# A change to a kernel

A Trainium2 kernel in raw Bass. Each change is traced through the code before it is run; then its result is given, and at the end why.

## The inputs

From the reference program:

~~~python
kernel_name = 'mk_adj_preln_d4_adj_r2_5cfa3b'
~~~

The reference program's inputs, by name, type and shape:

~~~text
x: float32 [8, 1024, 128]
adj: int32 [8, 1024, 1024]
L0_gnn_W: float32 [256, 128]
L0_gnn_b: float32 [128]
L1_gnn_W: float32 [128, 128]
L1_gnn_a: float32 [256, 1]
L2_gnn_W: float32 [128, 128]
L2_gnn_a: float32 [256, 1]
L3_gnn_Wq: float32 [128, 128]
L3_gnn_bq: float32 [128]
L3_gnn_Wk: float32 [128, 128]
L3_gnn_bk: float32 [128]
L3_gnn_Wv: float32 [128, 128]
L3_gnn_bv: float32 [128]
L3_gnn_Wo: float32 [128, 128]
L3_gnn_bo: float32 [128]
~~~

## The kernel

This version passes the check below. Parts that the changes do not touch are left out, as marked.

~~~python
import concourse.bass as bass
from concourse import mybir
# ... lines 3 to 8 stand in the diff
ACT = mybir.ActivationFunctionType
AX = mybir.AxisListType.X
B, N, C = 8, 1024, 128
P = 128
T = N // P
# ... lines 14 to 20 stand in the diff
HUGE = 3e38
ALPHA = (0.0, 0.2)
TERMS = ((0, 0), (0, 1), (0, 2), (1, 0), (1, 1), (2, 0))
KQ = D * len(TERMS)
# ... lines 25 to 31 stand in the diff
LN_STEPS = 5 + 3 * NEWTON + 1
def apart(eng):
    eng.nop(nofuse=True)
class Count:
    def __init__(self, sem, per):
        self.sem, self.per = sem, per
    def of(self, g, n):
        return g * self.per + n
    def before(self, g, n):
        return g * self.per + (n - self.per)
def not_first(g):
    return not isinstance(g, int) or g > 0
class Chain:
    def __init__(self, count, g, n=0):
        self.sem, self.count, self.g, self.n = count.sem, count, g, n
    def next(self):
        self.n += 1
        assert self.n <= self.count.per
        return self.count.of(self.g, self.n)
def build(nc, x, adj, W0, b0, W1, a1, W2, a2, Wq, bq, Wk, bk, Wv, bv, Wo, bo, out):
    ctx = ExitStack()
    with ctx:
        def sb(name, shape, dt=F32):
            return ctx.enter_context(nc.sbuf_tensor(name, shape, dt))
        def sem(name):
            return ctx.enter_context(nc.semaphore(name))
        def count(name, per):
            return Count(sem(name), per)
        ident = sb("ident", [P, P])
# ... lines 61 to 67 stand in the diff
        wadd = [sb("wadd1", [P, C + 2]), sb("wadd2", [P, C + 2])]
# ... lines 69 to 76 left out
        xA = sb("xA", [P, T, C])
# ... lines 78 to 84 stand in the diff
        agg = sb("agg", [P, 2, C])
# ... lines 86 to 88 left out
        outT = sb("outT", [P, 2, N])
        xn = outT[:, 0, :].rearrange("p (t c) -> p t c", t=T)
# ... lines 91 to 97 stand in the diff
        erow = sb("erow", [1, N])
# ... lines 99 to 103 left out
        c3row = sb("c3row", [3, N], BF16)
# ... lines 105 to 108 left out
        stackq = U1[:, 0:H * N // 2].bitcast(BF16).rearrange("p (h n) -> p h n", h=H)
        stackk = U1[:, H * N // 2:H * N].bitcast(BF16).rearrange("p (h n) -> p h n", h=H)
# ... lines 111 to 118 left out
        qk = U2[:, 0:2 * N].rearrange("p (b n) -> p b n", b=2)
        qkr = U2[:, 2 * N:4 * N].rearrange("p (b n) -> p b n", b=2)
        PT3 = U2[:, :].rearrange("p (b h n) -> p b h n", b=2, h=GH)
        att = U2[:, 0:N]
# ... lines 123 to 129 stand in the diff
        rdh = sb("rdh", [P, 2, T, GH])
        ps = ctx.enter_context(nc.psum_tensor("ps", [P, 8, HALF], F32))
        hscr = nc.dram_tensor("hscr", (N + 1, C), F32).ap()
        def banks(b):
            return ps[:, b:b + 2, :].rearrange("p b n -> p (b n)")
        def bankb(b):
            return ps[:, b, :].bitcast(BF16)
        ABANK = 7
        OUTB = 4
        MXB = 5
# ... lines 140 to 142 left out
        s_setdve = sem("s_setdve")
        s_setact = sem("s_setact")
        s_zero = sem("s_zero")
        s_ready = sem("s_ready")
        x_loaded = count("x_loaded", 16)
        adjk_loaded = [count("adjk0", 16 * T // 2), count("adjk1", 16 * T // 2)]
        keys_made = count("keys_made", T)
# ... lines 150 to 156 left out
        rows_used = count("rows_used", T)
# ... lines 158 to 168 stand in the diff
        hT_full = count("hT_full", 3)
# ... lines 170 to 186 left out
        pv_full = count("pv_full", 2 * len(ADD_TILES))
# ... lines 188 to 195 left out
        qk_act = count("qk_act", 6)
        qk_dve = count("qk_dve", 4)
        stacked = [count(f"stacked{h}", 16 * STACK_DMAS) for h in range(H)]
# ... lines 199 to 205 stand in the diff
        p_ready = count("p_ready", 2 * 2 * T * 2)
        pv3_done = count("pv3_done", 2 * 2 * T)
        out_evac = count("out_evac", 2 * 2)
# ... lines 209 to 214 left out
        xo_ready = count("xo_ready", 1)
# ... lines 216 to 226 stand in the diff
            col = lambda v: v.rearrange("(n a) -> n a", a=1)
# ... lines 228 to 254 left out
            def load_stacks(g):
                for h in range(H):
                    for side, stack in ((0, stackq), (1, stackk)):
                        if h == 0 and side == 0:
                            sp.wait_ge(pv_full.sem, pv_full.of(g, 2 * len(ADD_TILES)))
                            sp.wait_ge(qk_act.sem, qk_act.of(g, 6))
                            sp.wait_ge(qk_dve.sem, qk_dve.of(g, 4))
# ... lines 262 to 267 stand in the diff
                        sp.wait_ge(mb_made.sem, mb_made.of(g, t - 1))
                    elif not_first(g):
                        sp.wait_ge(mb_made.sem, mb_made.before(g, T - 1 + t))
                    sp.dma_start(adjm[:, t % 2, :], adj[g, t * P:(t + 1) * P, :]).then_inc(adjm_loaded[t % 2].sem, 16)
# ... lines 272 to 286 stand in the diff
            graphs(sp, both, first, last)
        @block.gpsimd
# ... lines 289 to 295 stand in the diff
            pool.wait_ge(s_zero, 16)
            def gather(g):
                for t in range(T):
# ... lines 299 to 303 left out
                    elif not_first(g):
                        pool.wait_ge(rows_used.sem, rows_used.before(g, T - 1 + t))
                    apart(pool)
                    for k in range(S):
                        pool.indirect_dma_start(
# ... lines 309 to 326 stand in the diff
            dve.wait_ge(s_setdve, 3)
            dve.wait_ge(s_setpe, 1)
            V.tensor_copy(wT[:, :, :], ps[:, 0, :].rearrange("p (t n) -> p t n", t=4))
            V.tensor_copy(wtmp[:, :, :], ps[:, 1, 0:2 * P].rearrange("p (t n) -> p t n", t=2)).then_inc(s_setdve, 1)
            dve.wait_ge(s_setdve, 4)
# ... lines 332 to 372 left out
            def norm_A(g):
                dve.wait_ge(x_loaded.sem, x_loaded.of(g, 16))
                if not_first(g):
                    dve.wait_ge(h_stored.sem, h_stored.before(g, 16))
                if not_first(g):
                    dve.wait_ge(hTA_full.sem, hTA_full.before(g, 2))
                ch = Chain(ch_lnA, g)
# ... lines 380 to 406 stand in the diff
                if t >= 2:
                    dve.wait_ge(aggT_full.sem, aggT_full.of(g, t - 1))
                else:
                    if not_first(g):
# ... lines 411 to 413 left out
            def finish_rows(g, t):
                dve.wait_ge(l0_full.sem, l0_full.of(g, t + 1))
                V.scalar_tensor_tensor(out=xA[:, t, :], in0=ps[:, ABANK, P:2 * P], scalar=0.0, in1=x0[:, t, :],
                                       op0=ALU.max, op1=ALU.add).then_inc(abank_dve.sem, 1)
            def reduce_step(g, t):
# ... lines 419 to 426 stand in the diff
                    dve.wait_ge(erow_full.sem, erow_full.before(g, 1))
                V.tensor_scalar(ecol[:, :], vals[:, :, 0], 0.0, None, ALU.is_equal).then_inc(ch.sem, 1)
                dve.wait_ge(ch.sem, ch.next())
                V.tensor_scalar(nancol[:, :], ecol[:, :], HUGE, HUGE, ALU.mult, ALU.mult).then_inc(ch.sem, 1)
                dve.wait_ge(ch.sem, ch.next())
# ... lines 432 to 438 stand in the diff
                    dve.wait_ge(abank_dve.sem, abank_dve.of(g, T))
                    if not_first(g):
                        dve.wait_ge(hT_full.sem, hT_full.before(g, 3))
                else:
                    dve.wait_ge(x_ready.sem, x_ready.of(g, l))
                    dve.wait_ge(hT_full.sem, hT_full.of(g, l))
                layernorm(ch, xA if l == 0 else xB, xn, lnB).then_inc(ch.sem, 1)
                dve.wait_ge(ch.sem, ch.next())
            def add_cols(g, l):
                dve.wait_ge(proj_act.sem, proj_act.of(g, l + 1))
                ch = Chain(ch_c, g, CH_C * l)
                V.tensor_scalar(dcs[:, 0, :], haug[:, :, C], 1.0 - ALPHA[l], None, ALU.mult)
                V.tensor_scalar(dcs[:, 1, :], haug[:, :, C], ALPHA[l], None, ALU.mult).then_inc(ch.sem, 1)
                dve.wait_ge(ch.sem, ch.next())
            def add_max(g, l):
# ... lines 454 to 482 left out
            def add_logits(g, l):
                dve.wait_ge(ns_ready.sem, ns_ready.of(g, l + 1))
                for jt in range(T):
                    n = l * T + jt
                    dve.wait_ge(bias_full.sem, bias_full.of(g, n + 1))
                    if n >= 2:
                        dve.wait_ge(pt_ready.sem, pt_ready.of(g, n - 1))
                    V.scalar_tensor_tensor(out=Z[:, jt % 2, :], in0=NS, scalar=dcs[:, 0, jt:jt + 1],
                                           in1=banks(2 * (jt % 2)), op0=ALU.max, op1=ALU.add).then_inc(z_ready.sem, 1)
            def add_out(g, l):
# ... lines 493 to 522 left out
            def qkv(g):
# ... lines 524 to 529 left out
                dve.wait_ge(qk_act.sem, qk_act.of(g, 2))
                V.tensor_tensor(qkr[:, 0, :], qk[:, 0, :], parts[:, 0, 0, :], ALU.subtract).then_inc(qk_dve.sem, 1)
                dve.wait_ge(qk_act.sem, qk_act.of(g, 4))
                V.tensor_tensor(qkr[:, 1, :], qk[:, 1, :], parts[:, 1, 0, :], ALU.subtract).then_inc(qk_dve.sem, 1)
# ... lines 534 to 543 stand in the diff
                        for n in range(2):
# ... lines 545 to 548 left out
                            apart(dve)
                            V.tensor_tensor_reduce(
# ... lines 551 to 556 stand in the diff
                V.tensor_tensor(neg, mxp[:, 0, :, :], mxp[:, 1, :, :], ALU.max).then_inc(ch.sem, 1)
                dve.wait_ge(ch.sem, ch.next())
                V.tensor_scalar(m3[:, :, :, 0], neg, -1.0, None, ALU.mult).then_inc(ch.sem, 1)
                dve.wait_ge(ch.sem, ch.next())
# ... lines 561 to 576 left out
            def last_residual(g):
# ... lines 578 to 581 left out
                last.then_inc(xo_ready.sem, 1)
            def stage_B(g, a):
                def beside(what, *args):
                    if a is not None:
# ... lines 586 to 614 stand in the diff
            def first(g):
                norm_A(g)
                for t in range(T):
# ... lines 618 to 625 stand in the diff
            act.wait_ge(s_setdve, 6)
            def evac_hA(g):
                for n in range(2):
                    act.wait_ge(hTA_full.sem, hTA_full.of(g, n + 1))
                    if n == 0:
                        if not_first(g):
                            act.wait_ge(l0_full.sem, l0_full.before(g, T))
                    A.activation(hTA[:, n * HALF:(n + 1) * HALF], ps[:, ABANK, :], ACT.Copy).then_inc(abank_act.sem, 1)
            def evac_agg(g, t):
                act.wait_ge(aggT_full.sem, aggT_full.of(g, t + 1))
# ... lines 636 to 653 stand in the diff
            def add_evac(g, l):
                act.wait_ge(proj_full.sem, proj_full.of(g, l + 1))
                for n, (t0, t1) in enumerate(ADD_TILES):
                    m = t1 - t0
                    last = A.activation(haug[:, t0:t1, 0:C + 2], ps[:, 2 + n, 0:m * (C + 2)].rearrange(
                        "p (t c) -> p t c", t=m), ACT.Copy)
                last.then_inc(proj_act.sem, 1)
                act.wait_ge(ns_full.sem, ns_full.of(g, l + 1))
                if l == 0:
                    if not_first(g):
                        act.wait_ge(o_stored.sem, o_stored.before(g, 16))
                A.activation(NS, banks(0), ACT.Copy).then_inc(ns_ready.sem, 1)
            def add_exp(g, l):
                for jt in range(T):
                    n = l * T + jt
                    act.wait_ge(z_ready.sem, z_ready.of(g, n + 1))
                    kw = dict(bias=dcs[:, 1, jt:jt + 1]) if l else {}
                    A.activation(PT[:, jt, :], Z[:, jt % 2, :], ACT.Exp, **kw).then_inc(pt_ready.sem, 1)
                act.wait_ge(cs_full.sem, cs_full.of(g, l + 1))
                A.activation(colsum[:, :], ps[0:1, 3, 0:AW], ACT.Copy).then_inc(cs_ready.sem, 1)
                if l == 0:
                    act.wait_ge(ym_ready.sem, ym_ready.of(g, 1))
                    A.activation(ye, ym, ACT.Exp).then_inc(ye_ready.sem, 1)
            def qk_evac(g):
# ... lines 678 to 686 left out
                for n in range(2):
                    act.wait_ge(qk_dve.sem, qk_dve.of(g, n + 1))
                    A.activation(parts[:, n, 1, :], qkr[:, n, :], ACT.Copy).then_inc(qk_act.sem, 1)
            def max_rows(g, grp):
                act.wait_ge(m3_full.sem, m3_full.of(g, grp + 1))
# ... lines 692 to 740 stand in the diff
            pe.wait_ge(s_wload, 16 * LOADS)
            pe.wait_ge(s_setdve, 3)
            for n in range(4):
                pe.transpose(ps[:, 0, n * P:(n + 1) * P], wnat[:, n, :], ident[:, :])
# ... lines 745 to 752 left out
            def trans_hA(g):
                pe.wait_ge(hA_ready.sem, hA_ready.of(g, 1))
                for n in range(2):
                    if n == 0:
                        if not_first(g):
                            pe.wait_ge(abank_dve.sem, abank_dve.before(g, T))
                    else:
                        pe.wait_ge(abank_act.sem, abank_act.of(g, 1))
# ... lines 761 to 799 stand in the diff
                    pe.wait_ge(z_ready.sem, z_ready.of(g, 2 * T))
                for t in range(T):
                    last = pe.transpose(ps[:, t // 4, (t % 4) * P:(t % 4 + 1) * P], xn[:, t, :], ident[:, :])
                last.then_inc(hT_full.sem, 1)
            def add_proj(g, l):
# ... lines 805 to 808 left out
                for n, (t0, t1) in enumerate(ADD_TILES):
                    for t in range(t0, t1):
                        o = ps[:, 2 + n, (t - t0) * (C + 2):(t - t0 + 1) * (C + 2)]
                        last = M(o, hT[:, t * P:(t + 1) * P], wadd[l][:, :], start=True, stop=True)
                last.then_inc(proj_full.sem, 1)
# ... lines 814 to 823 stand in the diff
                last.then_inc(c3_full.sem, 1)
# ... lines 825 to 827 left out
                for jt in range(T):
                    if jt >= 2:
# ... lines 830 to 837 stand in the diff
                for jt in range(T):
                    last = M(ps[0:1, 3, 0:AW], ones[:, 0:1], haug[:, jt, :], start=(jt == 0), stop=(jt == T - 1))
# ... lines 840 to 863 left out
            def scores_max(g, h, t):
# ... lines 865 to 870 left out
                for n in range(2):
# ... lines 872 to 874 left out
# ... lines 875 to 919 stand in the diff
                    if grp == 0:
                        pe.wait_ge(p_ready.sem, p_ready.of(g, 2 * 2 * T * 2))
                    for t in range(T):
                        last = pe.transpose(ps[:, 2 * grp + t // 4, (t % 4) * P:(t % 4 + 1) * P],
# ... lines 924 to 932 left out
                for t in range(T):
                    o = ps[:, t // 4, (t % 4) * P:(t % 4 + 1) * P]
# ... lines 935 to 975 stand in the diff
# ... lines 976 to 980 left out
    for name in _INS:
        a = np.ascontiguousarray(inputs[name])
        arrays[f"in_{name}"] = a
        args.append(nc.dram_tensor(f"in_{name}", a.shape, mybir.dt.from_np(a.dtype), kind="ExternalInput").ap())
    args.append(nc.dram_tensor("out_x", (B, N, C), F32, kind="ExternalOutput").ap())
    build(nc, *args)
    return run_bass_kernel_spmd(nc, [arrays], core_ids=[0]).results[0]["out_x"]
~~~

## The check

Each version is built for the chip and then run in the instruction-level simulator with its race detector on. The run must end, and the outputs must be finite and agree with the reference within bounds. A version can fail by a data race, a semaphore race, a deadlock, NaN or inf, wrong values, a read of memory that it has not written, or a refusal by the build. The simulator fills memory that was never written with NaN and refuses most reads of bytes that still belong to an earlier tile.

## Change 1, to the kernel above

~~~diff
--- before.py
+++ after.py
@@ -3,6 +3,7 @@
 from contextlib import ExitStack
 F32 = mybir.dt.float32
 BF16 = mybir.dt.bfloat16
+FP8 = mybir.dt.float8e4
 I32 = mybir.dt.int32
 U32 = mybir.dt.uint32
 ALU = mybir.AluOpType
@@ -14,7 +15,11 @@
 HALF = N // 2
 S = 25
 ROUNDS = (S + 7) // 8
+WB = 4
+NW = N // WB
+TK = 4 + 6 + 2 * (2 * ROUNDS - 1)
 H, D = 8, C // 8
+VW = D + 1
 GH = 4
 EPS = 1e-5
 BIG = 2.0 ** 100
@@ -25,7 +30,8 @@
 KS = KQ + 3
 AW = C + 3
 ADD_TILES = ((0, 3), (3, 6), (6, 8))
-STACK_DMAS = 2 * len(TERMS)
+STACK_DMAS = 2 * len(TERMS) + 1
+LATE = 10
 NEWTON = 3
 LOADS = 16
 CH_C = 1 + 6
@@ -61,7 +67,10 @@
         identb = sb("identb", [P, P], BF16)
         ones = sb("ones", [P, P])
         onesb = sb("onesb", [P, P], BF16)
-        revj = sb("revj", [P, N])
+        wbase = sb("wbase", [P, NW])
+        wbit = sb("wbit", [P, 2, WB], I32)
+        identbig = sb("identbig", [P, P], BF16)
+        ones3 = sb("ones3", [3, N], BF16)
         zrow = sb("zrow", [1, C])
         w0 = sb("w0", [P, 2, C])
         b0r = sb("b0r", [1, C])
@@ -78,7 +87,12 @@
         hA = sb("hA", [P, T, C])
         hTA = sb("hTA", [P, N])
         adjk = sb("adjk", [P, 2, N], I32)
-        key = sb("key", [P, N])
+        word = sb("word", [P, NW])
+        key = sb("key", [P, NW])
+        wtop = sb("wtop", [P, 8 * ROUNDS])
+        wint = sb("wint", [P, 2, 8 * ROUNDS], I32)
+        bits = sb("bits", [P, 2, 8 * ROUNDS * WB], I32)
+        key2 = sb("key2", [P, 8 * ROUNDS * WB])
         vals = sb("vals", [P, T, 8 * ROUNDS])
         idx = sb("idx", [P, T, S], U32)
         rows = sb("rows", [P, 2, S * C])
@@ -91,7 +105,7 @@
         hT = outT[:, 1, :]
         adjm = sb("adjm", [P, 2, N], I32)
         mb = sb("mb", [P, T, N], BF16)
-        mbT = sb("mbT", [P, T, N], BF16)
+        mT = sb("mT", [P, 2, T, N], FP8)
         junk = sb("junk", [P, 2, N], BF16)
         ecol = sb("ecol", [P, T])
         nancol = sb("nancol", [P, T])
@@ -123,7 +137,7 @@
         attT = U2[:, N:2 * N]
         xo = U2[:, 2 * N:3 * N].rearrange("p (t c) -> p t c", t=T)
         parts = sb("parts", [P, 2, 3, N], BF16)
-        vaug = sb("vaug", [P, T, H, 32])
+        vaug = sb("vaug", [P, T, H, VW])
         mxp = sb("mxp", [P, 2, GH, T])
         mneg = sb("mneg", [P, 3, GH, T])
         m3 = sb("m3", [P, GH, T, 4], BF16)
@@ -158,11 +172,11 @@
         aggT_full = count("aggT_full", T)
         l0_full = count("l0_full", T)
         ch_lnA = count("ch_lnA", LN_STEPS)
-        ch_tk = count("ch_tk", T * (2 * ROUNDS - 1))
+        ch_tk = count("ch_tk", T * TK)
         adjm_loaded = [count("adjm0", 16 * T // 2), count("adjm1", 16 * T // 2)]
         mb_made = count("mb_made", T)
-        mbT_full = count("mbT_full", T)
-        mbT_made = count("mbT_made", T)
+        mT_full = count("mT_full", T)
+        mT_made = count("mT_made", T)
         erow_full = count("erow_full", 1)
         erow_ready = count("erow_ready", 1)
         ch_mb = count("ch_mb", 3)
@@ -199,7 +213,7 @@
         mx_full = count("mx_full", H * 2 * T)
         mx_used = count("mx_used", H * 2 * T)
         ch_m = count("ch_m", 2 * 4)
-        m_ready = count("m_ready", 3)
+        m_ready = count("m_ready", 2)
         m3_full = count("m3_full", 2)
         m3_ready = count("m3_ready", H)
         st_full = count("st_full", 2 * 2 * T * 2)
@@ -216,11 +230,12 @@
         o_stored = count("o_stored", 16)
         block = ctx.enter_context(nc.Block())
         def graphs(eng, both, first, last):
-            first(0)
-            both(0)
-            with eng.Fori(1, B - 1) as g:
-                both(g)
-            last(B - 1)
+            first(0, 0)
+            both(0, 0)
+            with eng.Fori(1, B - 2, 2) as g:
+                both(g, 1)
+                both(g + 1, 0)
+            last(B - 1, (B - 1) % 2)
         @block.sync
         def _(sp):
             row = lambda v: v.rearrange("(a n) -> a n", a=1)
@@ -262,6 +277,7 @@
                         for n, term in enumerate(TERMS):
                             sp.dma_start(stack[n * D:(n + 1) * D, h, :],
                                          parts[h * D:(h + 1) * D, side, term[side], :]).then_inc(stacked[h].sem, 16)
+                    sp.dma_start(stackk[KQ:KS, h, :], ones3[:, :]).then_inc(stacked[h].sem, 16)
             def load_M(g):
                 for t in range(T):
                     if t >= 2:
@@ -272,15 +288,15 @@
             def store(g):
                 sp.wait_ge(xo_ready.sem, xo_ready.of(g, 1))
                 sp.dma_start(out[g, :, :].rearrange("(t p) c -> p t c", p=P), xo).then_inc(o_stored.sem, 16)
-            def first(g):
+            def first(g, par):
                 load_A(g)
                 load_M(g)
-            def both(g):
+            def both(g, par):
                 load_A(g + 1)
                 load_stacks(g)
+                load_M(g + 1)
                 store(g)
-                load_M(g + 1)
-            def last(g):
+            def last(g, par):
                 load_stacks(g)
                 store(g)
                 sp.wait_ge(o_stored.sem, 16 * B)
@@ -289,7 +305,7 @@
         def _(pool):
             pool.memset(ident[:, :], 0.0).then_inc(s_ready, 1)
             pool.memset(zrow[:, :], 0.0).then_inc(s_const, 1)
-            pool.iota(revj[:, :].bitcast(I32), pattern=[[-1, N]], base=N, channel_multiplier=0).then_inc(s_ready, 1)
+            pool.iota(wbase[:, :].bitcast(I32), pattern=[[-2 ** WB, NW]], base=2 ** WB * NW, channel_multiplier=0).then_inc(s_ready, 1)
             pool.wait_ge(s_ready, 2)
             pool.affine_select(out=ident[:, :], in_=ident[:, :], compare_op=ALU.not_equal, fill=1.0,
                                base=0, pattern=[[-1, P]], channel_multiplier=1).then_inc(s_ready, 1)
@@ -309,18 +325,24 @@
                             out=rows[:, t % 2, k * C:(k + 1) * C], out_offset=None, in_=hscr[:, :],
                             in_offset=bass.IndirectOffsetOnAxis(ap=idx[:, t, k:k + 1], axis=0),
                         ).then_inc(gathered[t % 2].sem, 16)
-            graphs(pool, lambda g: gather(g + 1), gather, lambda g: None)
+            graphs(pool, lambda g, par: gather(g + 1), lambda g, par: gather(g), lambda g, par: None)
         @block.vector
         def _(dve):
             V = dve
             V.memset(ones[:, :], 1.0)
             V.memset(haug[:, :, :], 1.0)
             V.memset(vaug[:, :, :, :], 1.0)
+            V.memset(ones3[:, :], 1.0)
+            V.memset(ps[:, OUTB, :], 0.0)
+            for b in range(WB):
+                V.memset(wbit[:, 0, b:b + 1], WB - 1 - b)
+                V.memset(wbit[:, 1, b:b + 1], b)
             V.memset(onesb[:, :], 1.0).then_inc(s_setdve, 1)
             dve.wait_ge(s_setdve, 1)
             dve.wait_ge(s_ready, 3)
             V.tensor_copy(identb[:, :], ident[:, :])
-            V.tensor_copy(revj[:, :], revj[:, :].bitcast(I32)).then_inc(s_setdve, 1)
+            V.tensor_scalar(identbig[:, :], ident[:, :], BIG, None, ALU.mult)
+            V.tensor_copy(wbase[:, :], wbase[:, :].bitcast(I32)).then_inc(s_setdve, 1)
             dve.wait_ge(s_setdve, 2)
             dve.wait_ge(s_wload, 16 * LOADS)
             V.tensor_scalar(bqk[:, 0:1], bqk[:, 0:1], 0.25, None, ALU.mult).then_inc(s_setdve, 1)
@@ -380,27 +402,53 @@
                 layernorm(ch, x0, hA, lnA).then_inc(ch.sem, 1)
                 dve.wait_ge(ch.sem, ch.next())
                 V.tensor_scalar(hA[:, :, :], hA[:, :, :], 0.0, None, ALU.max).then_inc(hA_ready.sem, 1)
+            def eight_by_eight(ch, top, keys):
+                for r in range(ROUNDS):
+                    V.max(top[:, 8 * r:8 * r + 8], keys).then_inc(ch.sem, 1)
+                    dve.wait_ge(ch.sem, ch.next())
+                    apart(dve)
+                    if r < ROUNDS - 1:
+                        V.match_replace(keys, top[:, 8 * r:8 * r + 8], keys, 0.0).then_inc(ch.sem, 1)
+                        dve.wait_ge(ch.sem, ch.next())
+                        apart(dve)
             def topk(g, t):
                 dve.wait_ge(adjk_loaded[t % 2].sem, adjk_loaded[t % 2].of(g, 16 * (t // 2 + 1)))
-                ch = Chain(ch_tk, g, t * (2 * ROUNDS - 1))
-                ins = V.scalar_tensor_tensor(out=key[:, :], in0=adjk[:, t % 2, :], scalar=0.0, in1=revj[:, :],
-                                             op0=ALU.not_equal, op1=ALU.mult)
-                ins.then_inc(keys_made.sem, 1)
+                ch = Chain(ch_tk, g, t * TK)
+                a = adjk[:, t % 2, :].rearrange("p (w b) -> p w b", b=WB)
+                V.scalar_tensor_tensor(out=word[:, :], in0=a[:, :, 0], scalar=2.0, in1=a[:, :, 1],
+                                       op0=ALU.mult, op1=ALU.add).then_inc(ch.sem, 1)
+                dve.wait_ge(ch.sem, ch.next())
+                V.scalar_tensor_tensor(out=word[:, :], in0=word[:, :], scalar=2.0, in1=a[:, :, 2],
+                                       op0=ALU.mult, op1=ALU.add).then_inc(ch.sem, 1)
+                dve.wait_ge(ch.sem, ch.next())
+                V.scalar_tensor_tensor(out=word[:, :], in0=word[:, :], scalar=2.0, in1=a[:, :, 3],
+                                       op0=ALU.mult, op1=ALU.add).then_inc(keys_made.sem, 1)
                 dve.wait_ge(keys_made.sem, keys_made.of(g, t + 1))
+                V.scalar_tensor_tensor(out=key[:, :], in0=word[:, :], scalar=0.0, in1=wbase[:, :],
+                                       op0=ALU.is_gt, op1=ALU.mult).then_inc(ch.sem, 1)
+                dve.wait_ge(ch.sem, ch.next())
+                V.tensor_tensor(key[:, :], key[:, :], word[:, :], ALU.add).then_inc(ch.sem, 1)
+                dve.wait_ge(ch.sem, ch.next())
                 apart(dve)
-                for r in range(ROUNDS):
-                    v8 = vals[:, t, 8 * r:8 * r + 8]
-                    last = V.max(v8, key[:, :])
-                    if r == ROUNDS - 1:
-                        last.then_inc(ch.sem, 1)
-                        dve.wait_ge(ch.sem, ch.next())
-                    else:
-                        last.then_inc(ch.sem, 1)
-                        dve.wait_ge(ch.sem, ch.next())
-                        apart(dve)
-                        V.match_replace(key[:, :], v8, key[:, :], 0.0).then_inc(ch.sem, 1)
-                        dve.wait_ge(ch.sem, ch.next())
-                        apart(dve)
+                eight_by_eight(ch, wtop, key[:, :])
+                V.tensor_copy(wint[:, 0, :], wtop[:, :]).then_inc(ch.sem, 1)
+                dve.wait_ge(ch.sem, ch.next())
+                V.tensor_scalar(wint[:, 1, :], wint[:, 0, :], 2, ~3, ALU.logical_shift_right,
+                                ALU.bitwise_and).then_inc(ch.sem, 1)
+                dve.wait_ge(ch.sem, ch.next())
+                spread = lambda v: v.rearrange("p (w a) -> p w a", a=1).broadcast_to([P, 8 * ROUNDS, WB])
+                along = lambda v: v.rearrange("p (a b) -> p a b", a=1).broadcast_to([P, 8 * ROUNDS, WB])
+                bit, place = (bits[:, n, :].rearrange("p (w b) -> p w b", b=WB) for n in range(2))
+                V.tensor_tensor(bit, spread(wint[:, 0, :]), along(wbit[:, 0, :]), ALU.logical_shift_right).then_inc(ch.sem, 1)
+                dve.wait_ge(ch.sem, ch.next())
+                V.tensor_scalar(bit, bit, 1, None, ALU.bitwise_and).then_inc(ch.sem, 1)
+                dve.wait_ge(ch.sem, ch.next())
+                V.tensor_tensor(place, spread(wint[:, 1, :]), along(wbit[:, 1, :]), ALU.subtract).then_inc(ch.sem, 1)
+                dve.wait_ge(ch.sem, ch.next())
+                V.tensor_tensor(key2[:, :].rearrange("p (w b) -> p w b", b=WB), bit, place, ALU.mult).then_inc(ch.sem, 1)
+                dve.wait_ge(ch.sem, ch.next())
+                apart(dve)
+                eight_by_eight(ch, vals[:, t, :], key2[:, :])
                 V.tensor_scalar(idx[:, t, :], vals[:, t, 0:S], -1.0, float(N), ALU.mult, ALU.add).then_inc(idx_ready.sem, 1)
             def reduce_rows(g, t):
                 dve.wait_ge(gathered[t % 2].sem, gathered[t % 2].of(g, 16 * S * (t // 2 + 1)))
@@ -419,8 +467,6 @@
                 reduce_rows(g, t)
                 if t >= 1:
                     finish_rows(g, t - 1)
-                if t == T - 1:
-                    finish_rows(g, t)
             def empties(g):
                 ch = Chain(ch_mb, g)
                 if not_first(g):
@@ -432,7 +478,7 @@
                 V.tensor_scalar(nancol[:, :], nancol[:, :], 0.0, None, ALU.mult).then_inc(ch.sem, 1)
                 dve.wait_ge(ch.sem, ch.next())
                 dve.wait_ge(erow_full.sem, erow_full.of(g, 1))
-                V.tensor_copy(erow[:, :], banks(0)[0:1, :]).then_inc(erow_ready.sem, 1)
+                V.tensor_copy(erow[:, :], banks(MXB)[0:1, :]).then_inc(erow_ready.sem, 1)
             def norm_B(g, l):
                 ch = Chain(ch_lnB, g, l * LN_STEPS)
                 if l == 0:
@@ -534,10 +580,7 @@
                 for n in range(2):
                     dve.wait_ge(qk_act.sem, qk_act.of(g, 5 + n))
                     V.tensor_tensor(parts[:, n, 2, :], qkr[:, n, :], parts[:, n, 1, :], ALU.subtract).then_inc(qk_dve.sem, 1)
-            def set_ones(g):
-                dve.wait_ge(pv_full.sem, pv_full.of(g, 2 * len(ADD_TILES)))
-                V.memset(stackk[KQ:KS, :, :], 1.0).then_inc(m_ready.sem, 1)
-            def head_max(g, grp):
+            def head_max(g, grp, after_head):
                 for hh in range(GH):
                     h = grp * GH + hh
                     for t in range(T):
@@ -551,6 +594,7 @@
                                 out=junk[:, 0, n * HALF:(n + 1) * HALF], in0=ps[:, MXB + n, :],
                                 in1=mb[:, t, n * HALF:(n + 1) * HALF], scale=1.0, scalar=-HUGE, op0=ALU.add,
                                 op1=ALU.max, accum_out=mxp[:, n, hh, t:t + 1]).then_inc(mx_used.sem, 1)
+                    after_head(hh)
                 ch = Chain(ch_m, g, 4 * grp)
                 neg, r = mneg[:, 0, :, :], mneg[:, 1, :, :]
                 dve.wait_ge(mx_used.sem, mx_used.of(g, (grp + 1) * GH * T * 2))
@@ -586,29 +630,34 @@
                         what(a, *args)
                 beside(norm_A)
                 beside(topk, 0)
-                for l in range(2):
-                    norm_B(g, l)
-                    beside(topk, 1 + 3 * l)
-                    add_cols(g, l)
-                    add_max(g, l)
-                    beside(topk, 2 + 3 * l)
-                    add_logits(g, l)
-                    if l == 1:
-                        beside(reduce_step, 1)
-                    beside(topk, 3 + 3 * l)
-                    add_out(g, l)
-                    if l == 0:
-                        beside(reduce_step, 0)
+                norm_B(g, 0)
+                beside(topk, 1)
+                add_cols(g, 0)
+                add_max(g, 0)
+                beside(topk, 2)
+                add_logits(g, 0)
+                beside(topk, 3)
+                beside(reduce_step, 0)
+                add_out(g, 0)
+                norm_B(g, 1)
+                beside(reduce_step, 1)
+                beside(topk, 4)
+                add_cols(g, 1)
+                add_max(g, 1)
+                beside(topk, 5)
+                beside(reduce_step, 2)
+                add_logits(g, 1)
+                beside(topk, 6)
+                beside(reduce_step, 3)
+                add_out(g, 1)
                 norm_B(g, 2)
-                set_ones(g)
                 qkv(g)
                 beside(topk, 7)
-                beside(reduce_step, 2)
-                head_max(g, 0)
-                beside(reduce_step, 3)
-                head_max(g, 1)
-                for t in range(4, T):
-                    beside(reduce_step, t)
+                beside(reduce_step, 4)
+                head_max(g, 0, lambda hh: beside(reduce_step, 5) if hh == 1 else None)
+                beside(reduce_step, 6)
+                head_max(g, 1, lambda hh: beside(reduce_step, 7) if hh == 1 else None)
+                beside(finish_rows, 7)
                 normalise(g)
                 last_residual(g)
                 beside(empties)
@@ -618,8 +667,9 @@
                     topk(g, t)
                 for t in range(T):
                     reduce_step(g, t)
+                finish_rows(g, T - 1)
                 empties(g)
-            graphs(dve, lambda g: stage_B(g, g + 1), first, lambda g: stage_B(g, None))
+            graphs(dve, lambda g, par: stage_B(g, g + 1), lambda g, par: first(g), lambda g, par: stage_B(g, None))
         @block.scalar
         def _(act):
             A = act
@@ -636,18 +686,18 @@
                 if t >= 1:
                     act.wait_ge(l0_full.sem, l0_full.of(g, t))
                 A.activation(aggT[:, :], ps[:, ABANK, 0:P], ACT.Copy).then_inc(abank_act.sem, 1)
-            def masks(g):
-                if not_first(g):
+            def mask(g, t):
+                if t == 0 and not_first(g):
                     act.wait_ge(mx_used.sem, mx_used.before(g, H * 2 * T))
-                for t in range(T):
-                    act.wait_ge(adjm_loaded[t % 2].sem, adjm_loaded[t % 2].of(g, 16 * (t // 2 + 1)))
-                    if t == 0:
-                        if not_first(g):
-                            act.wait_ge(mbT_full.sem, mbT_full.before(g, T))
-                    A.activation(mb[:, t, :], adjm[:, t % 2, :], ACT.Copy, bias=-BIG, scale=BIG).then_inc(mb_made.sem, 1)
-                for jt in range(T):
-                    act.wait_ge(mbT_full.sem, mbT_full.of(g, jt + 1))
-                    A.activation(mbT[:, jt, :], bankb(jt % 4), ACT.Copy).then_inc(mbT_made.sem, 1)
+                act.wait_ge(adjm_loaded[t % 2].sem, adjm_loaded[t % 2].of(g, 16 * (t // 2 + 1)))
+                if t == 0 and not_first(g):
+                    act.wait_ge(mT_full.sem, mT_full.before(g, T))
+                A.activation(mb[:, t, :], adjm[:, t % 2, :], ACT.Copy, bias=-BIG, scale=BIG).then_inc(mb_made.sem, 1)
+            def mask_T(g, par, jt):
+                act.wait_ge(mT_full.sem, mT_full.of(g, jt + 1))
+                apart(act)
+                A.activation(mT[:, par, jt, :], bankb(MXB + jt % 2), ACT.Copy, scale=1.0 / BIG,
+                             saturate=False).then_inc(mT_made.sem, 1)
             def relu_T(g, l):
                 act.wait_ge(hT_full.sem, hT_full.of(g, l + 1))
                 A.activation(hT[:, :], banks(0), ACT.Relu).then_inc(hT_ready.sem, 1)
@@ -692,49 +742,65 @@
                 for hh in range(GH):
                     A.activation(stackq[KQ:KS, grp * GH + hh, :], bankb(MXB)[32 * hh:32 * hh + 3, :],
                                  ACT.Copy).then_inc(m3_ready.sem, 1)
-            def exps(g, grp):
-                for ih in range(2):
-                    for jt in range(T):
-                        n = (grp * 2 + ih) * T + jt
-                        for pair in range(2):
-                            act.wait_ge(st_full.sem, st_full.of(g, 2 * n + pair + 1))
-                            if n >= 2 and pair == 0:
-                                act.wait_ge(pv3_done.sem, pv3_done.of(g, n - 1))
-                            A.activation(PT3[:, n % 2, 2 * pair:2 * pair + 2, :], ps[:, 2 * pair:2 * pair + 2, :],
-                                         ACT.Exp).then_inc(p_ready.sem, 1)
+            def exps(g, grp, beside_step):
+                def out_copy(ih):
                     act.wait_ge(pv3_done.sem, pv3_done.of(g, (grp * 2 + ih + 1) * T))
                     A.activation(outT[:, grp, ih * HALF:(ih + 1) * HALF], ps[:, OUTB, :], ACT.Copy).then_inc(out_evac.sem, 1)
+                for k in range(2 * T):
+                    n = grp * 2 * T + k
+                    for pair in range(2):
+                        act.wait_ge(st_full.sem, st_full.of(g, 2 * n + pair + 1))
+                        if n >= 2 and pair == 0:
+                            act.wait_ge(pv3_done.sem, pv3_done.of(g, n - 1))
+                        A.activation(PT3[:, n % 2, 2 * pair:2 * pair + 2, :], ps[:, 2 * pair:2 * pair + 2, :],
+                                     ACT.Exp).then_inc(p_ready.sem, 1)
+                        if k == T and pair == 0:
+                            out_copy(0)
+                    beside_step(k)
+                out_copy(1)
             def att_evac(g):
                 act.wait_ge(attT_full.sem, attT_full.of(g, 1))
                 A.activation(attT, banks(MXB), ACT.Copy).then_inc(attT_ready.sem, 1)
-            def stage_B(g, a):
+            def stage_B(g, a, par):
                 def beside(what, *args):
                     if a is not None:
                         what(a, *args)
                 beside(evac_hA)
-                for l in range(2):
-                    relu_T(g, l)
-                    add_evac(g, l)
-                    add_exp(g, l)
-                    beside(evac_agg, l)
+                relu_T(g, 0)
+                add_evac(g, 0)
+                add_exp(g, 0)
+                beside(evac_agg, 0)
+                relu_T(g, 1)
+                add_evac(g, 1)
+                beside(evac_agg, 1)
+                add_exp(g, 1)
+                beside(evac_agg, 2)
                 relu_T(g, 2)
+                beside(evac_agg, 3)
                 qk_evac(g)
-                beside(evac_agg, 2)
+                beside(evac_agg, 4)
+                beside(evac_agg, 5)
                 max_rows(g, 0)
-                beside(evac_agg, 3)
-                exps(g, 0)
+                beside(evac_agg, 6)
+                exps(g, 0, lambda k: beside(evac_agg, 7) if k == LATE else None)
                 max_rows(g, 1)
-                exps(g, 1)
-                for t in range(4, T):
-                    beside(evac_agg, t)
+                def masks(k):
+                    if k < T:
+                        beside(mask, k)
+                    else:
+                        beside(mask_T, 1 - par, k - T)
+                exps(g, 1, masks)
                 att_evac(g)
-                beside(masks)
             def first(g):
                 evac_hA(g)
                 for t in range(T):
                     evac_agg(g, t)
-                masks(g)
-            graphs(act, lambda g: stage_B(g, g + 1), first, lambda g: stage_B(g, None))
+                for t in range(T):
+                    mask(g, t)
+                for t in range(T):
+                    mask_T(g, 0, t)
+            graphs(act, lambda g, par: stage_B(g, g + 1, par), lambda g, par: first(g),
+                   lambda g, par: stage_B(g, None, par))
         @block.tensor
         def _(pe):
             M = pe.matmul
@@ -761,39 +827,43 @@
                     for t in range(4 * n, 4 * n + 4):
                         last = pe.transpose(ps[:, ABANK, (t % 4) * P:(t % 4 + 1) * P], hA[:, t, :], ident[:, :])
                     last.then_inc(hTA_full.sem, 1)
-            def agg_tile(g, t):
+            def agg_T(g, t):
                 pe.wait_ge(rows_used.sem, rows_used.of(g, t + 1))
                 if t == 0:
                     pe.wait_ge(abank_act.sem, abank_act.of(g, 2))
                 else:
                     pe.wait_ge(abank_dve.sem, abank_dve.of(g, t))
                 pe.transpose(ps[:, ABANK, 0:P], agg[:, t % 2, :], ident[:, :]).then_inc(aggT_full.sem, 1)
+            def agg_out(g, t):
                 pe.wait_ge(abank_act.sem, abank_act.of(g, 3 + t))
                 o = ps[:, ABANK, P:2 * P]
                 M(o, hTA[:, t * P:(t + 1) * P], w0[:, 0, :], start=True, stop=False)
                 M(o, aggT[:, :], w0[:, 1, :], start=False, stop=False)
                 M(o, ones[0:1, :], b0r[:, :], start=False, stop=True).then_inc(l0_full.sem, 1)
-            def masks_T(g):
+            def agg_tile(g, t):
+                agg_T(g, t)
+                agg_out(g, t)
+            def erow_T(g):
                 pe.wait_ge(ch_mb.sem, ch_mb.of(g, 1))
-                if not_first(g):
-                    pe.wait_ge(xo_ready.sem, xo_ready.before(g, 1))
-                for t in range(T):
-                    last = M(ps[0:1, t // 4, (t % 4) * P:(t % 4 + 1) * P], ecol[:, t:t + 1], ident[:, :],
+                pe.wait_ge(mT_made.sem, mT_made.of(g, T))
+                for t in range(T):
+                    last = M(ps[0:1, MXB + t // 4, (t % 4) * P:(t % 4 + 1) * P], ecol[:, t:t + 1], ident[:, :],
                              start=True, stop=True)
                 last.then_inc(erow_full.sem, 1)
-                pe.wait_ge(mb_made.sem, mb_made.of(g, T))
-                pe.wait_ge(erow_ready.sem, erow_ready.of(g, 1))
-                for jt in range(T):
-                    if jt >= 4:
-                        pe.wait_ge(mbT_made.sem, mbT_made.of(g, jt - 3))
-                    for t in range(T):
-                        last = pe.transpose(bankb(jt % 4)[:, t * P:(t + 1) * P], mb[:, t, jt * P:(jt + 1) * P],
-                                            identb[:, :])
-                    last.then_inc(mbT_full.sem, 1)
+            def mask_T(g, jt):
+                if jt == 0:
+                    pe.wait_ge(mb_made.sem, mb_made.of(g, T))
+                if jt >= 2:
+                    pe.wait_ge(mT_made.sem, mT_made.of(g, jt - 1))
+                for t in range(T):
+                    last = pe.transpose(bankb(MXB + jt % 2)[:, t * P:(t + 1) * P], mb[:, t, jt * P:(jt + 1) * P],
+                                        identb[:, :])
+                last.then_inc(mT_full.sem, 1)
             def trans_x(g, l):
                 pe.wait_ge(ch_lnB.sem, ch_lnB.of(g, (l + 1) * LN_STEPS))
                 if l == 0:
-                    pe.wait_ge(mbT_made.sem, mbT_made.of(g, T))
+                    if not_first(g):
+                        pe.wait_ge(xo_ready.sem, xo_ready.before(g, 1))
                 elif l == 1:
                     pe.wait_ge(z_ready.sem, z_ready.of(g, T))
                 else:
@@ -814,10 +884,12 @@
                 for n in range(2):
                     last = M(ps[:, n, :], wsrc[l][:, :], hT[:, n * HALF:(n + 1) * HALF], start=True, stop=True)
                 last.then_inc(ns_full.sem, 1)
+                if l == 0:
+                    pe.wait_ge(erow_ready.sem, erow_ready.of(g, 1))
                 for n in range(2):
                     last = M(ps[:, MXB + n, :], wdst[l][:, :], hT[:, n * HALF:(n + 1) * HALF], start=True, stop=True)
                 last.then_inc(d_full.sem, 1)
-            def add_bias(g, l):
+            def add_bias(g, l, par):
                 pe.wait_ge(c_ready.sem, c_ready.of(g, l + 1))
                 for t in range(T):
                     last = pe.transpose(bankb(MXB)[0:3, t * P:(t + 1) * P], c3[:, t, 0:3], identb[:, :])
@@ -830,8 +902,8 @@
                         pe.wait_ge(z_ready.sem, z_ready.of(g, l * T + jt - 1))
                     for n in range(2):
                         o = ps[:, 2 * (jt % 2) + n, :]
-                        M(o, identb[:, :], mbT[:, jt, n * HALF:(n + 1) * HALF], start=True, stop=False)
-                        last = M(o, onesb[0:3, :], c3row[:, n * HALF:(n + 1) * HALF], start=False, stop=True)
+                        M(o, onesb[0:3, :], c3row[:, n * HALF:(n + 1) * HALF], start=True, stop=False)
+                        last = M(o, identbig[:, :], mT[:, par, jt, n * HALF:(n + 1) * HALF], start=False, stop=True)
                     last.then_inc(bias_full.sem, 1)
             def add_pv(g, l):
                 pe.wait_ge(z_ready.sem, z_ready.of(g, (l + 1) * T))
@@ -875,45 +947,46 @@
                     M(ps[:, MXB + n, :], stackq[0:KQ, h, t * P:(t + 1) * P], stackk[0:KQ, h, n * HALF:(n + 1) * HALF],
                       start=True, stop=True).then_inc(mx_full.sem, 1)
             def max_rows(g, grp):
-                pe.wait_ge(m_ready.sem, m_ready.of(g, 2 + grp))
+                pe.wait_ge(m_ready.sem, m_ready.of(g, 1 + grp))
                 for hh in range(GH):
                     for t in range(T):
                         last = pe.transpose(bankb(MXB)[32 * hh:32 * hh + 3, t * P:(t + 1) * P], m3[:, hh, t, 0:3],
                                             identb[:, :])
                 last.then_inc(m3_full.sem, 1)
-            def attend(g, grp, beside_step):
-                def scores(ih, jt):
-                    n = (grp * 2 + ih) * T + jt
-                    for pair in range(2):
-                        if n == 0:
-                            if pair == 0:
-                                pe.wait_ge(qk_act.sem, qk_act.of(g, 3))
-                        else:
-                            pe.wait_ge(p_ready.sem, p_ready.of(g, 2 * (n - 1) + pair + 1))
-                        for k in range(2):
-                            h = grp * GH + 2 * pair + k
-                            o = ps[:, 2 * pair + k, :]
-                            M(o, stackk[0:KS, h, jt * P:(jt + 1) * P], stackq[0:KS, h, ih * HALF:(ih + 1) * HALF],
-                              start=True, stop=False)
-                            last = M(o, identb[:, :], mbT[:, jt, ih * HALF:(ih + 1) * HALF], start=False, stop=True)
-                        last.then_inc(st_full.sem, 1)
+            def attend(g, grp, par, beside_half):
+                def scores(k, pair):
+                    n = grp * 2 * T + k
+                    ih, jt = k // T, k % T
+                    if n > 0:
+                        pe.wait_ge(p_ready.sem, p_ready.of(g, 2 * (n - 1) + pair + 1))
+                    elif pair == 0:
+                        pe.wait_ge(qk_act.sem, qk_act.of(g, 3))
+                    for m in range(2):
+                        h = grp * GH + 2 * pair + m
+                        o = ps[:, 2 * pair + m, :]
+                        M(o, stackk[0:KS, h, jt * P:(jt + 1) * P], stackq[0:KS, h, ih * HALF:(ih + 1) * HALF],
+                          start=True, stop=False)
+                        last = M(o, identbig[:, :], mT[:, par, jt, ih * HALF:(ih + 1) * HALF], start=False, stop=True)
+                    last.then_inc(st_full.sem, 1)
+                def sums(k):
+                    n = grp * 2 * T + k
+                    ih, jt = k // T, k % T
+                    pe.wait_ge(p_ready.sem, p_ready.of(g, 2 * n + 2))
+                    if jt == 0 and n > 0:
+                        pe.wait_ge(out_evac.sem, out_evac.of(g, grp * 2 + ih))
+                    for hh in range(GH):
+                        last = M(ps[32 * hh:32 * hh + VW, OUTB, :], vaug[:, jt, grp * GH + hh, :], PT3[:, n % 2, hh, :],
+                                 start=(jt == 0), stop=(jt == T - 1), tile_position=(0, 32 * hh))
+                    last.then_inc(pv3_done.sem, 1)
                 pe.wait_ge(m3_ready.sem, m3_ready.of(g, (grp + 1) * GH))
-                scores(0, 0)
-                for ih in range(2):
-                    for jt in range(T):
-                        n = (grp * 2 + ih) * T + jt
-                        if (ih, jt) != (1, T - 1):
-                            nxt = ih * T + jt + 1
-                            scores(nxt // T, nxt % T)
-                        beside_step(ih * T + jt)
-                        pe.wait_ge(p_ready.sem, p_ready.of(g, 2 * n + 2))
-                        if jt == 0 and n > 0:
-                            pe.wait_ge(out_evac.sem, out_evac.of(g, grp * 2 + ih))
-                        for hh in range(GH):
-                            h = grp * GH + hh
-                            last = M(ps[32 * hh:32 * hh + 32, OUTB, :], vaug[:, jt, h, :], PT3[:, n % 2, hh, :],
-                                     start=(jt == 0), stop=(jt == T - 1), tile_position=(0, 32 * hh))
-                        last.then_inc(pv3_done.sem, 1)
+                for k in range(2 * T):
+                    scores(k, 0)
+                    beside_half(2 * k)
+                    if k > 0:
+                        sums(k - 1)
+                    scores(k, 1)
+                    beside_half(2 * k + 1)
+                sums(2 * T - 1)
             def project(g):
                 for grp in range(2):
                     pe.wait_ge(out_evac.sem, out_evac.of(g, 2 * grp + 2))
@@ -935,41 +1008,55 @@
                     M(o, attT[:, t * P:(t + 1) * P], wT[:, 3, :], start=True, stop=False)
                     last = M(o, ones[0:1, :], bor[:, :], start=False, stop=True)
                 last.then_inc(y3_full.sem, 1)
-            def stage_B(g, a):
+            def stage_B(g, a, par):
                 def beside(what, *args):
                     if a is not None:
                         what(a, *args)
                 beside(trans_hA)
-                for l in range(2):
-                    trans_x(g, l)
-                    add_proj(g, l)
-                    add_bias(g, l)
-                    add_pv(g, l)
-                    beside(agg_tile, l)
+                trans_x(g, 0)
+                add_proj(g, 0)
+                add_bias(g, 0, par)
+                add_pv(g, 0)
+                beside(agg_tile, 0)
+                trans_x(g, 1)
+                add_proj(g, 1)
+                beside(agg_tile, 1)
+                add_bias(g, 1, par)
+                beside(agg_tile, 2)
+                add_pv(g, 1)
                 trans_x(g, 2)
+                beside(agg_tile, 3)
                 qkv(g)
-                beside(agg_tile, 2)
+                beside(agg_tile, 4)
                 for h in range(GH):
                     for t in range(T):
                         scores_max(g, h, t)
+                beside(agg_tile, 5)
                 max_rows(g, 0)
-                beside(agg_tile, 3)
-                def next_max(n):
-                    for t in range(2):
-                        scores_max(g, GH + n // 4, 2 * (n % 4) + t)
-                attend(g, 0, next_max)
+                beside(agg_tile, 6)
+                def next_max(half):
+                    scores_max(g, GH + half // T, half % T)
+                    if half == 2 * LATE + 1:
+                        beside(agg_T, 7)
+                    if half == 2 * LATE + 3:
+                        beside(agg_out, 7)
+                attend(g, 0, par, next_max)
                 max_rows(g, 1)
-                attend(g, 1, lambda n: None)
-                for t in range(4, T):
-                    beside(agg_tile, t)
+                def next_mask(half):
+                    if half >= 2 * T and half % 2:
+                        beside(mask_T, half // 2 - T)
+                attend(g, 1, par, next_mask)
                 project(g)
-                beside(masks_T)
+                beside(erow_T)
             def first(g):
                 trans_hA(g)
                 for t in range(T):
                     agg_tile(g, t)
-                masks_T(g)
-            graphs(pe, lambda g: stage_B(g, g + 1), first, lambda g: stage_B(g, None))
+                for t in range(T):
+                    mask_T(g, t)
+                erow_T(g)
+            graphs(pe, lambda g, par: stage_B(g, g + 1, par), lambda g, par: first(g),
+                   lambda g, par: stage_B(g, None, par))
 _INS = ['x', 'adj', 'L0_gnn_W', 'L0_gnn_b', 'L1_gnn_W', 'L1_gnn_a', 'L2_gnn_W', 'L2_gnn_a', 'L3_gnn_Wq', 'L3_gnn_bq',
         'L3_gnn_Wk', 'L3_gnn_bk', 'L3_gnn_Wv', 'L3_gnn_bv', 'L3_gnn_Wo', 'L3_gnn_bo']
 def kernel(**inputs):
~~~

### Trace

**Step 1. Hunks in order.**
- Constants: FP8, `WB`=4, `NW`=256, `TK`, `VW`=17, `LATE`=10. `STACK_DMAS` becomes 13.
- Buffers: `revj` goes. `wbase`, `wbit`, `identbig`, `ones3`, `word`, `wtop`, `wint`, `bits` and `key2` come in. `mbT` becomes a two-parity FP8 `mT`, and `vaug` narrows.
- Semaphores: `ch_tk` has 8·`TK`, `mT_full`/`mT_made` replace the `mbT` pair, and `m_ready` drops to 2.
- `graphs`: `Fori(1, B - 2, 2)` with a parity.
- SP: `ones3` DMAs are added, and `load_M` moves before `store`.
- Pool and DVE setup: iota of `wbase`, memsets including bank `OUTB`.
- DVE: `topk` through words, `finish_rows(7)` separate, `erow` from `banks(MXB)`, `set_ones` removed, `stage_B` reordered.
- ACT: `mask`/`mask_T` move inside `exps`, `out_copy(0)` is delayed, `evac_agg` calls move.
- PE: `agg_tile` is split, `erow_T` and `mask_T` use banks 5 and 6, `attend` is restructured, `stage_B` reordered.

**Step 2. Does the loop cover graphs 1 to 6 with the right parity?** The old `Fori(1, B - 1)` had to stop at 6, because `last` takes 7; the end is therefore exclusive. The new loop gives g = 1, 3, 5, running pairs (1,2), (3,4), (5,6). Odd graphs use parity 1 and `mask_T(a, 1 - par, ...)` writes the other half, so `last(7, 1)` finds its data.

**Step 3. Is the word arithmetic right, and does the chain count fit?** `word` is 8a0+4a1+2a2+a3, and `wbase` is 4096−16w. The key shifted by 2 and masked with ~3 gives 1024−4w. Subtracting b gives N−j, and the bit comes from a shift by 3−b. An empty word gives a zero bit, so its product is zero and its index is N, the zero row. The top 32 nonzero words hold at least the first 25 neighbours. `ch.next()` runs 2+2+7+6+7 = 24 times, and `TK` = 4+6+2·7 = 24. All reads of `adjk` finish before `keys_made` is signalled, since each earlier word step is awaited.

**Step 4. Are the stack ones ordered?** The added DMA follows the h = 0 waits on `pv_full`, `qk_act` and `qk_dve`. Twelve term DMAs plus one make 13, which is the new constant. `ones3` is three rows, as is `KQ:KS`. Removing `set_ones` removes one `m_ready` increment, and PE now waits for `1 + grp`. The increment inside `head_max` is left out.

**Step 5. Bank 4 with 17-row outputs.** `out_copy` reads all 128 partitions, but PE now writes only rows 32hh to 32hh+16. The remaining rows hold the setup memset or `add_pv`'s data, so they were written. The normalisation lines that would pick columns are left out.

**Step 6. Does `attend` advance?** For k = 8, PE issues `scores(8,0)`, then `sums(7)`, then `scores(8,1)`. ACT runs exp(8,0), then `out_copy(0)`, which waits for `pv3_done` 8 in group 0; `sums(7)` supplies it. `sums(8)` needs `out_evac` 1, and it comes after that copy. At half 21 `agg_T(7)` runs; ACT evacuates it after step 10, and `agg_out(7)` comes at half 23. This part makes progress.

**Step 7. Do masks and SP advance?** `mask(a, k)` runs at k = 0..7 of group 1, needing `adjm`. `load_M(a)` is now before `store(g)`, so it does not wait for `xo_ready`. PE's `mask_T` begins at half 17, k = 8, after all eight masks can be made. `erow_T` waits for all `mT_made`, and `add_proj` at l = 0 waits for `erow_ready` before reusing banks 5 and 6.

**Step 8. Do the aggregation steps in the two additive layers advance? Tile 0, with g = 0, a = 1.** DVE runs `reduce_step(1, 0)` before `add_out(0, 0)`. PE runs `agg_tile(1, 0)` after `add_pv(0, 0)`, and ACT runs `evac_agg(1, 0)` after `add_exp(0, 0)`. The column-sum matmuls and the rest of `add_pv(0, 0)` precede the aggregation on PE, and `reduce_step(1, 0)` does not wait for that aggregation, so `cs_full` and `ym_ready` both come and ACT can leave `add_exp`.

**Step 9. Tile 1.** PE runs `add_proj(0, 1)` and then `agg_tile(1, 1)`. ACT runs `add_evac(0, 1)` and then `evac_agg(1, 1)`, before `add_exp`. DVE has run `reduce_step(1, 1)` after `norm_B(0, 1)`. The wait `abank_act.of(1, 4)` is met by two copies from `evac_hA` and two from `evac_agg`. No cycle forms.

**Step 10. Tile 2.** The PE order is `add_bias(g, 1, par)`, `beside(agg_tile, 2)`, `add_pv(g, 1)`. In `agg_tile(1, 2)`, `agg_T` can run: `reduce_step(1, 2)` precedes `add_logits(0, 1)` on DVE and gives `rows_used` 3 and `abank_dve` 2. Then `agg_out` waits at `pe.wait_ge(abank_act.sem, abank_act.of(g, 3 + t))`, which is count 5 of graph 1. The printed increments are two in `evac_hA` and one per `evac_agg`, so count 5 is `evac_agg(1, 2)`.

The ACT order is `beside(evac_agg, 1)`, `add_exp(g, 1)`, `beside(evac_agg, 2)`. `add_exp(0, 1)` handles its eight exps and then stops at `act.wait_ge(cs_full.sem, cs_full.of(g, l + 1))`, count 2.

**Step 11. Can `cs_full` reach 2 before `agg_tile(1, 2)`?** ACT then copies `ps[0:1, 3, 0:AW]`. The matmuls producing it, `M(ps[0:1, 3, 0:AW], ones[:, 0:1], haug[:, jt, :], ...)`, stand in `add_pv` after its wait on `z_ready`. The increment line itself is left out, but the signal must follow these matmuls for the copy to be valid. In `add_bias` bank 3 still holds the odd tiles' bias, which rules out an earlier sum. `add_pv(0, 1)` is behind `agg_out(1, 2)` on PE.

PE therefore waits for `evac_agg(1, 2)`, while ACT waits for `add_pv(0, 1)`. Each engine has its own instruction stream, as the Trainium skill's page on the architecture states, and a semaphore wait holds up what follows in it. The skill's ScalarE queue is strict FIFO (PSUM page), and TensorE only pulls weight loads ahead, not matmuls past a wait. Nothing else raises either semaphore, so no timing escapes the cycle.

**Step 12. Later tiles, briefly.** `evac_agg(3)` follows `relu_T(2)` and PE's `agg_tile(3)` follows `trans_x(2)`, which agree. Tiles 4 to 6 agree around `qk_evac` and `max_rows(0)`. Only tile 2 is crossed.

**Step 13. Weighing.** The cycle is met in the first `both(0, 0)`, on every schedule. The remaining uncertainties are builder acceptance of the shift with `~3` and of the FP8 moving operand beside bf16 weights; the Trainium skill does not say that either is refused. The forecast is a deadlock between PE's wait on `abank_act` and ACT's wait on `cs_full`.

Verdict before the run: it deadlocks (chance of passing: 4 in 100).

### Result

The version deadlocked.

~~~text
DeadlockException: Deadlock detected!
simulate(): machine quiescent with 53 timeline(s) still parked — deadlock:
  core 0 I-11532: parked on SemWait { wait: SyncWait { sync_type: semaphore, id: 148, ant_name: Some("cs_full"), wait_mode: sem_ge_imm, wait_value: Some(2), wait_reg: None }, receive_overhead_ns: 8 }
  core 0 I-123: parked on SemWait { wait: SyncWait { sync_type: semaphore, id: 150, ant_name: Some("pv_full"), wait_mode: sem_ge_imm, wait_value: Some(6), wait_reg: None }, receive_overhead_ns: 0 }
  core 0 I-13666: parked on SemWait { wait: SyncWait { sync_type: semaphore, id: 114, ant_name: Some("abank_act"), wait_mode: sem_ge_imm, wait_value: Some(15), wait_reg: None }, receive_overhead_ns: 29 }
[cut]
~~~

## Trying a fix

Step 10 found it. PE is the one parked on `abank_act` 15: ten per graph plus count 5 of graph 1, owed by `evac_agg(1, 2)`. ACT is parked on `cs_full` 2, SP on `pv_full` 6. ACT must evacuate between its exps and the sums.

~~~diff
--- before.py
+++ after.py
@@ -714,5 +714,5 @@
                         act.wait_ge(o_stored.sem, o_stored.before(g, 16))
                 A.activation(NS, banks(0), ACT.Copy).then_inc(ns_ready.sem, 1)
-            def add_exp(g, l):
+            def add_exp(g, l, before_sums=lambda: None):
                 for jt in range(T):
                     n = l * T + jt
@@ -720,4 +720,5 @@
                     kw = dict(bias=dcs[:, 1, jt:jt + 1]) if l else {}
                     A.activation(PT[:, jt, :], Z[:, jt % 2, :], ACT.Exp, **kw).then_inc(pt_ready.sem, 1)
+                before_sums()
                 act.wait_ge(cs_full.sem, cs_full.of(g, l + 1))
                 A.activation(colsum[:, :], ps[0:1, 3, 0:AW], ACT.Copy).then_inc(cs_ready.sem, 1)
@@ -774,6 +775,5 @@
                 add_evac(g, 1)
                 beside(evac_agg, 1)
-                add_exp(g, 1)
-                beside(evac_agg, 2)
+                add_exp(g, 1, lambda: beside(evac_agg, 2))
                 relu_T(g, 2)
                 beside(evac_agg, 3)
~~~

After its eight exps ACT evacuates tile 2, whose transpose PE issues right after `add_bias`; `agg_out` then runs and `add_pv` supplies `cs_full`. The exps still precede the evacuation, so `add_logits` is not starved. The counts stay as they were, and DVE's `reduce_step(1, 3)` gets its `l0_full`. Tiles 3 to 7 and the masks agree on recount. What remains is a race or wrong values in parts that the deadlock kept from running. Chance of passing: 77 in 100.

The patched version passed the check.

The run confirms that evacuating tile 2 between the exps and the sums breaks the cycle; it was not run on a chip. The patch cures the fault with no semaphore or wait added, and PE's new order stays whole. ACT gives up issuing the sums' copy straight after the exps. PE could instead be split as for tile 7, with `agg_out` after `add_pv(g, 1)`, if the left-out lines of `add_pv` allow it: they must not wait for `add_out(g, 1)`, which on DVE stands behind the `l0_full` wait in `reduce_step(1, 3)`. The "must" of the try therefore holds only while PE's order is kept.

## Why change 1 failed

The rule comes from the code: a wait cannot be met by work queued behind an instruction that itself waits for work queued behind that wait. The original kernel kept the order safe: `add_pv(g, l)` before `beside(agg_tile, l)` on PE, `add_exp` before `evac_agg` on ACT.

A chip would hang too (not run): the skill's hang page names an unsatisfiable set of semaphore waits as a cause of hangs.

The trace in hindsight. The forecast was right, and steps 10 and 11 decided it. Step 11 inferred the left-out `cs_full` increment from the bank-3 matmuls; the message and the repair agree with it. Steps 4 and 5 left the `m_ready` increment and the normalisation columns open, and step 13 the shift with `~3` and the FP8 moving operand. The failing version built and ran, and the patched version keeps those lines and passed, so the check settles these doubts for the build and the simulator, not for a run on the chip. No second fault showed.

To carry over. When one graph's steps are interleaved with another's on several engines, write each engine's order side by side and check that every wait's producer does not stand behind a wait which the waiting engine must satisfy later, directly or through other engines.
